# Adjacency scatter of the last graph layer: completion counting and number of scatters in flight

A Trainium2 kernel in raw Bass, reviewed for correctness before it was run.

## The reference

~~~python
import numpy as np
import jax
import jax.numpy as jnp
def _softmax(x, axis=-1):
    return jax.nn.softmax(x, axis=axis)
def _gelu(x):
    return jax.nn.gelu(x, approximate=True)
def _silu(x):
    return jax.nn.silu(x)
def _sigmoid(x):
    return jax.nn.sigmoid(x)
def _layernorm(x, axis=-1, eps=1e-05):
    m = jnp.mean(x, axis=axis, keepdims=True)
    v = jnp.var(x, axis=axis, keepdims=True)
    return (x - m) / jnp.sqrt(v + eps)
def _scatter_add(tgt, idx, src, axis=0):
    return tgt.at[idx].add(src)
def _segment_sum(src, seg, n):
    return jax.ops.segment_sum(src, seg, n)
kernel_name = 'mk_gnn_preln_d4_gnn_r8_5c6352'
def setup_inputs(seed: int=0):
    np.random.seed(seed)
    _w = jnp.asarray
    def _rec_inputs():
        import jax
        import jax.numpy as jnp
        _gk = jax.random.key(seed)
        x = -0.0001126 + 1 * jax.random.normal(jax.random.fold_in(_gk, 1), (3750, 256), jnp.float32)
        _s = jax.random.randint(jax.random.fold_in(_gk, 2), (30000,), 0, 3750, jnp.int32)
        _d = jax.random.randint(jax.random.fold_in(_gk, 3), (30000,), 0, 3750, jnp.int32)
        _loop = jnp.arange(3750, dtype=jnp.int32)
        src = jnp.concatenate([_s, _d, _loop])
        dst = jnp.concatenate([_d, _s, _loop])
        _o = jnp.argsort(dst, stable=True)
        src = src[_o]
        dst = dst[_o]
        edge_attr_64 = 0.000279952 + 1.00013 * jax.random.normal(jax.random.fold_in(_gk, 13), (63750, 64), jnp.float32)
        edge_type_8 = jax.random.randint(jax.random.fold_in(_gk, 15), (63750,), 0, 8, jnp.int32)
        return (x, src, dst, edge_attr_64, edge_type_8)
    x, src, dst, edge_attr_64, edge_type_8 = _rec_inputs()
    def _L0_gnn_setup():
        import jax, jax.numpy as jnp
        import numpy as np
        N_NODES = 3750
        N_EDGES = 60000
        IN_FEAT = 256
        OUT_FEAT = 256
        N_RELS = 8
        N_HEADS = 4
        HEAD_DIM = OUT_FEAT // N_HEADS
        LEAKY_SLOPE = 0.2
        key = jax.random.key(seed)
        ks = jax.random.split(key, 8)
        inputs = jax.random.normal(ks[0], (N_NODES, IN_FEAT), dtype=jnp.float32)
        conv_weights = jax.random.normal(ks[1], (N_RELS, N_HEADS, IN_FEAT, HEAD_DIM), dtype=jnp.float32) * (1.0 / np.sqrt(IN_FEAT))
        attn_l = jax.random.normal(ks[2], (N_RELS, N_HEADS, HEAD_DIM), dtype=jnp.float32) * 0.1
        attn_r = jax.random.normal(ks[3], (N_RELS, N_HEADS, HEAD_DIM), dtype=jnp.float32) * 0.1
        h_bias = jax.random.normal(ks[4], (OUT_FEAT,), dtype=jnp.float32) * 0.02
        edge_src = jax.random.randint(ks[5], (N_EDGES,), 0, N_NODES, dtype=jnp.int32)
        edge_dst = jax.random.randint(ks[6], (N_EDGES,), 0, N_NODES, dtype=jnp.int32)
        edge_type = jax.random.randint(ks[7], (N_EDGES,), 0, N_RELS, dtype=jnp.int32)
        return {'inputs': inputs, 'conv_weights': conv_weights, 'attn_l': attn_l, 'attn_r': attn_r, 'h_bias': h_bias, 'edge_src': edge_src, 'edge_dst': edge_dst, 'edge_type': edge_type}
    _L0_gnn_all = _L0_gnn_setup()
    _L0_gnn_in = {k: v for k, v in _L0_gnn_all.items() if k in ('conv_weights', 'attn_l', 'attn_r', 'h_bias')}
    del _L0_gnn_all
    def _L1_gnn_setup():
        import jax, jax.numpy as jnp
        import numpy as np
        N_NODES = 12500
        N_EDGES = 400000
        IN_CH = 256
        N_CLUSTERS = 10
        def _gcn_conv(h, W, bias, edge_index, n_nodes):
            h = h @ W
            loop = jnp.arange(n_nodes, dtype=edge_index.dtype)
            src = jnp.concatenate([edge_index[0], loop])
            dst = jnp.concatenate([edge_index[1], loop])
            deg = jax.ops.segment_sum(jnp.ones_like(dst, dtype=h.dtype), dst, num_segments=n_nodes)
            dinv = jnp.where(deg > 0, jax.lax.rsqrt(deg), 0.0)
            norm = dinv[src] * dinv[dst]
            msg = h[src] * norm[:, None]
            out = jax.ops.segment_sum(msg, dst, num_segments=n_nodes)
            return out + bias
        key = jax.random.key(seed)
        k1, k2, k3, k4 = jax.random.split(key, 4)
        x = jax.random.normal(k1, (N_NODES, IN_CH), dtype=jnp.float32)
        edge_index = jax.random.randint(k2, (2, N_EDGES), 0, N_NODES, dtype=jnp.int64)
        batch = jnp.zeros((N_NODES,), dtype=jnp.int64)
        W = jax.random.normal(k3, (IN_CH, N_CLUSTERS), dtype=jnp.float32) * (1.0 / np.sqrt(IN_CH))
        bias = jnp.zeros((N_CLUSTERS,), dtype=jnp.float32)
        cluster_emb = jax.random.normal(k4, (N_CLUSTERS, IN_CH), dtype=jnp.float32) * 0.1
        return {'x': x, 'edge_index': edge_index, 'batch': batch, 'W': W, 'bias': bias, 'cluster_emb': cluster_emb}
    _L1_gnn_all = _L1_gnn_setup()
    _L1_gnn_in = {k: v for k, v in _L1_gnn_all.items() if k in ('W', 'bias', 'cluster_emb')}
    del _L1_gnn_all
    def _L2_gnn_setup():
        import jax, jax.numpy as jnp
        import numpy as np
        N = 12500
        E = 40000
        CIN = 256
        EDIM = 64
        EEMB = 256
        H = 1024
        LN_EPS = 1e-05
        def _ln(x, g, b):
            m = jnp.mean(x, axis=-1, keepdims=True)
            v = jnp.var(x, axis=-1, keepdims=True)
            return (x - m) * jax.lax.rsqrt(v + LN_EPS) * g + b
        key = jax.random.key(seed)
        ks = jax.random.split(key, 16)
        def w(k, i, o):
            return (jax.random.normal(k, (i, o), jnp.float32) / np.sqrt(i)).astype(jnp.float32)
        return {'x': jax.random.normal(ks[0], (N, CIN), jnp.float32), 'edge_index': jax.random.randint(ks[1], (2, E), 0, N, dtype=jnp.int64), 'edge_attr': jax.random.normal(ks[2], (E, EDIM), jnp.float32), 'eps': jnp.float32(0.0), 'ee_w1': w(ks[3], EDIM, EEMB), 'ee_b1': jnp.zeros((EEMB,), jnp.float32), 'ee_w2': w(ks[4], EEMB, CIN), 'ee_b2': jnp.zeros((CIN,), jnp.float32), 'w1': w(ks[5], CIN, H), 'b1': jnp.zeros((H,), jnp.float32), 'g1': jnp.ones((H,), jnp.float32), 'be1': jnp.zeros((H,), jnp.float32), 'w2': w(ks[6], H, H), 'b2': jnp.zeros((H,), jnp.float32), 'g2': jnp.ones((H,), jnp.float32), 'be2': jnp.zeros((H,), jnp.float32), 'w3': w(ks[7], H, CIN), 'b3': jnp.zeros((CIN,), jnp.float32), 'bn_g': jnp.ones((CIN,), jnp.float32), 'bn_b': jnp.zeros((CIN,), jnp.float32)}
    _L2_gnn_all = _L2_gnn_setup()
    _L2_gnn_in = {k: v for k, v in _L2_gnn_all.items() if k in ('eps', 'ee_w1', 'ee_b1', 'ee_w2', 'ee_b2', 'w1', 'b1', 'g1', 'be1', 'w2', 'b2', 'g2', 'be2', 'w3', 'b3', 'bn_g', 'bn_b')}
    del _L2_gnn_all
    def _L3_gnn_setup():
        import jax, jax.numpy as jnp
        import numpy as np
        EPS = 1e-05
        N_NODES = 1250
        N_EDGES = 40000
        D_IN = 256
        D_OUT = 256
        key = jax.random.key(seed)
        k_x, k_e, k_wl, k_bl, k_wr = jax.random.split(key, 5)
        x = jax.random.normal(k_x, (N_NODES, D_IN), dtype=jnp.float32)
        edge_index = jax.random.randint(k_e, (2, N_EDGES), 0, N_NODES, dtype=jnp.int64)
        gamma = jnp.ones((D_IN,), dtype=jnp.float32)
        beta = jnp.zeros((D_IN,), dtype=jnp.float32)
        s = 1.0 / np.sqrt(D_IN)
        W_l = jax.random.uniform(k_wl, (D_OUT, D_IN), dtype=jnp.float32, minval=-s, maxval=s)
        b_l = jax.random.uniform(k_bl, (D_OUT,), dtype=jnp.float32, minval=-s, maxval=s)
        W_r = jax.random.uniform(k_wr, (D_OUT, D_IN), dtype=jnp.float32, minval=-s, maxval=s)
        return {'x': x, 'edge_index': edge_index, 'gamma': gamma, 'beta': beta, 'W_l': W_l, 'b_l': b_l, 'W_r': W_r}
    _L3_gnn_all = _L3_gnn_setup()
    _L3_gnn_in = {k: v for k, v in _L3_gnn_all.items() if k in ('gamma', 'beta', 'W_l', 'b_l', 'W_r')}
    del _L3_gnn_all
    return {'x': x, 'src': src, 'dst': dst, 'edge_attr_64': edge_attr_64, 'edge_type_8': edge_type_8, 'L0_gnn_conv_weights': _L0_gnn_in['conv_weights'], 'L0_gnn_attn_l': _L0_gnn_in['attn_l'], 'L0_gnn_attn_r': _L0_gnn_in['attn_r'], 'L0_gnn_h_bias': _L0_gnn_in['h_bias'], 'L1_gnn_W': _L1_gnn_in['W'], 'L1_gnn_bias': _L1_gnn_in['bias'], 'L1_gnn_cluster_emb': _L1_gnn_in['cluster_emb'], 'L2_gnn_eps': _L2_gnn_in['eps'], 'L2_gnn_ee_w1': _L2_gnn_in['ee_w1'], 'L2_gnn_ee_b1': _L2_gnn_in['ee_b1'], 'L2_gnn_ee_w2': _L2_gnn_in['ee_w2'], 'L2_gnn_ee_b2': _L2_gnn_in['ee_b2'], 'L2_gnn_w1': _L2_gnn_in['w1'], 'L2_gnn_b1': _L2_gnn_in['b1'], 'L2_gnn_g1': _L2_gnn_in['g1'], 'L2_gnn_be1': _L2_gnn_in['be1'], 'L2_gnn_w2': _L2_gnn_in['w2'], 'L2_gnn_b2': _L2_gnn_in['b2'], 'L2_gnn_g2': _L2_gnn_in['g2'], 'L2_gnn_be2': _L2_gnn_in['be2'], 'L2_gnn_w3': _L2_gnn_in['w3'], 'L2_gnn_b3': _L2_gnn_in['b3'], 'L2_gnn_bn_g': _L2_gnn_in['bn_g'], 'L2_gnn_bn_b': _L2_gnn_in['bn_b'], 'L3_gnn_gamma': _L3_gnn_in['gamma'], 'L3_gnn_beta': _L3_gnn_in['beta'], 'L3_gnn_W_l': _L3_gnn_in['W_l'], 'L3_gnn_b_l': _L3_gnn_in['b_l'], 'L3_gnn_W_r': _L3_gnn_in['W_r']}
def reference(x, src, dst, edge_attr_64, edge_type_8, L0_gnn_conv_weights, L0_gnn_attn_l, L0_gnn_attn_r, L0_gnn_h_bias, L1_gnn_W, L1_gnn_bias, L1_gnn_cluster_emb, L2_gnn_eps, L2_gnn_ee_w1, L2_gnn_ee_b1, L2_gnn_ee_w2, L2_gnn_ee_b2, L2_gnn_w1, L2_gnn_b1, L2_gnn_g1, L2_gnn_be1, L2_gnn_w2, L2_gnn_b2, L2_gnn_g2, L2_gnn_be2, L2_gnn_w3, L2_gnn_b3, L2_gnn_bn_g, L2_gnn_bn_b, L3_gnn_gamma, L3_gnn_beta, L3_gnn_W_l, L3_gnn_b_l, L3_gnn_W_r):
    import jax
    import jax.numpy as jnp
    def _L0_gnn_ref(inputs, conv_weights, attn_l, attn_r, h_bias, edge_src, edge_dst, edge_type):
        import jax, jax.numpy as jnp
        import numpy as np
        N_NODES = 3750
        N_EDGES = 60000
        IN_FEAT = 256
        OUT_FEAT = 256
        N_RELS = 8
        N_HEADS = 4
        HEAD_DIM = OUT_FEAT // N_HEADS
        LEAKY_SLOPE = 0.2
        feat_all = jnp.einsum('ni,rhid->rnhd', inputs, conv_weights)
        feat_src_e = feat_all[edge_type, edge_src]
        feat_dst_e = feat_all[edge_type, edge_dst]
        el = jnp.sum(feat_src_e * attn_l[edge_type], axis=-1)
        er = jnp.sum(feat_dst_e * attn_r[edge_type], axis=-1)
        e = jax.nn.leaky_relu(el + er, negative_slope=LEAKY_SLOPE)
        m = jax.ops.segment_max(e, edge_dst, num_segments=N_NODES)
        ex = jnp.exp(e - m[edge_dst])
        denom = jax.ops.segment_sum(ex, edge_dst, num_segments=N_NODES)
        alpha = ex / denom[edge_dst]
        h = jax.ops.segment_sum(alpha[..., None] * feat_src_e, edge_dst, num_segments=N_NODES)
        h = h.reshape(N_NODES, OUT_FEAT) + h_bias
        return h
    def _L1_gnn_ref(x, edge_index, batch, W, bias, cluster_emb):
        import jax, jax.numpy as jnp
        import numpy as np
        N_NODES = 12500
        N_EDGES = 400000
        IN_CH = 256
        N_CLUSTERS = 10
        def _gcn_conv(h, W, bias, edge_index, n_nodes):
            h = h @ W
            loop = jnp.arange(n_nodes, dtype=edge_index.dtype)
            src = jnp.concatenate([edge_index[0], loop])
            dst = jnp.concatenate([edge_index[1], loop])
            deg = jax.ops.segment_sum(jnp.ones_like(dst, dtype=h.dtype), dst, num_segments=n_nodes)
            dinv = jnp.where(deg > 0, jax.lax.rsqrt(deg), 0.0)
            norm = dinv[src] * dinv[dst]
            msg = h[src] * norm[:, None]
            out = jax.ops.segment_sum(msg, dst, num_segments=n_nodes)
            return out + bias
        n_nodes = x.shape[0]
        h = x + jnp.sum(cluster_emb, axis=0)
        logits = _gcn_conv(h, W, bias, edge_index, n_nodes)
        s = jax.nn.softmax(logits, axis=1)
        p = s @ cluster_emb
        return x + p
    def _L2_gnn_ref(x, edge_index, edge_attr, eps, ee_w1, ee_b1, ee_w2, ee_b2, w1, b1, g1, be1, w2, b2, g2, be2, w3, b3, bn_g, bn_b):
        import jax, jax.numpy as jnp
        import numpy as np
        N = 12500
        E = 40000
        CIN = 256
        EDIM = 64
        EEMB = 256
        H = 1024
        LN_EPS = 1e-05
        def _ln(x, g, b):
            m = jnp.mean(x, axis=-1, keepdims=True)
            v = jnp.var(x, axis=-1, keepdims=True)
            return (x - m) * jax.lax.rsqrt(v + LN_EPS) * g + b
        n = x.shape[0]
        sl = jnp.arange(n, dtype=edge_index.dtype)
        ei = jnp.concatenate([edge_index, jnp.stack([sl, sl], axis=0)], axis=1)
        ea = jnp.concatenate([edge_attr, jnp.zeros((n, edge_attr.shape[1]), edge_attr.dtype)], axis=0)
        src, dst = (ei[0], ei[1])
        e = jax.nn.relu(ea @ ee_w1 + ee_b1) @ ee_w2 + ee_b2
        msg = x[src] + e
        agg = jax.ops.segment_sum(msg, dst, num_segments=n)
        h = (1.0 + eps) * x + agg
        h = jax.nn.relu(_ln(h @ w1 + b1, g1, be1))
        h = jax.nn.relu(_ln(h @ w2 + b2, g2, be2))
        y = h @ w3 + b3
        out = x + y
        out = _ln(out, bn_g, bn_b)
        return jax.nn.relu(out)
    def _L3_gnn_ref(x, edge_index, gamma, beta, W_l, b_l, W_r):
        import jax, jax.numpy as jnp
        import numpy as np
        EPS = 1e-05
        N_NODES = 1250
        N_EDGES = 40000
        D_IN = 256
        D_OUT = 256
        mu = jnp.mean(x, axis=-1, keepdims=True)
        var = jnp.mean(jnp.square(x - mu), axis=-1, keepdims=True)
        h = (x - mu) * jax.lax.rsqrt(var + EPS) * gamma + beta
        h = jax.nn.relu(h)
        src, dst = (edge_index[0], edge_index[1])
        n = h.shape[0]
        msg = h[src]
        summed = jax.ops.segment_sum(msg, dst, num_segments=n)
        deg = jax.ops.segment_sum(jnp.ones((src.shape[0],), dtype=h.dtype), dst, num_segments=n)
        agg = summed / jnp.maximum(deg, 1.0)[:, None]
        return agg @ W_l.T + b_l + h @ W_r.T
    edge_index = jnp.stack([src, dst])
    batch0 = jnp.zeros((3750,), jnp.int32)
    h = jnp.maximum(_layernorm(x, axis=-1), 0.0)
    x = x + _L0_gnn_ref(h, L0_gnn_conv_weights, L0_gnn_attn_l, L0_gnn_attn_r, L0_gnn_h_bias, src, dst, edge_type_8)
    h = jnp.maximum(_layernorm(x, axis=-1), 0.0)
    x = x + _L1_gnn_ref(h, edge_index, batch0, L1_gnn_W, L1_gnn_bias, L1_gnn_cluster_emb)
    h = jnp.maximum(_layernorm(x, axis=-1), 0.0)
    x = x + _L2_gnn_ref(h, edge_index, edge_attr_64, L2_gnn_eps, L2_gnn_ee_w1, L2_gnn_ee_b1, L2_gnn_ee_w2, L2_gnn_ee_b2, L2_gnn_w1, L2_gnn_b1, L2_gnn_g1, L2_gnn_be1, L2_gnn_w2, L2_gnn_b2, L2_gnn_g2, L2_gnn_be2, L2_gnn_w3, L2_gnn_b3, L2_gnn_bn_g, L2_gnn_bn_b)
    h = jnp.maximum(_layernorm(x, axis=-1), 0.0)
    x = x + _L3_gnn_ref(h, edge_index, L3_gnn_gamma, L3_gnn_beta, L3_gnn_W_l, L3_gnn_b_l, L3_gnn_W_r)
    return x
_drawn_inputs = setup_inputs
def setup_inputs(seed=0):
    import zlib
    import numpy as np
    out = dict(_drawn_inputs(seed))
    spreads = {'L1_gnn_bias': (0.0, 2.0),
     'L2_gnn_ee_b1': (0.0, 0.468),
     'L2_gnn_ee_b2': (0.0, 0.293),
     'L2_gnn_b1': (0.0, 2.0),
     'L2_gnn_g1': (1.0, 0.2),
     'L2_gnn_be1': (0.0, 0.336),
     'L2_gnn_b2': (0.0, 0.304),
     'L2_gnn_g2': (1.0, 0.2),
     'L2_gnn_be2': (0.0, 0.375),
     'L2_gnn_b3': (0.0, 0.1),
     'L2_gnn_bn_g': (1.0, 0.2),
     'L2_gnn_bn_b': (0.0, 0.1),
     'L3_gnn_gamma': (1.0, 0.2),
     'L3_gnn_beta': (0.0, 0.52)}
    factors = {'L0_gnn_h_bias': 2.868,
     'L1_gnn_W': 7.094,
     'L1_gnn_cluster_emb': 3.139,
     'L3_gnn_b_l': 3.859}
    for name, (base, spread) in spreads.items():
        noise = np.random.default_rng([zlib.crc32(name.encode()), seed]).standard_normal(out[name].shape)
        drawn = base * np.exp(spread * noise) if base else spread * noise
        out[name] = jnp.asarray(drawn.astype(out[name].dtype))
    for name, factor in factors.items():
        out[name] = (out[name] * factor).astype(out[name].dtype)
    return out
~~~

## The kernel before

This version passed the check below.

Parts that the change does not touch are left out, as marked.

~~~python
from contextlib import ExitStack
import concourse.bass as bass
from concourse import mybir
P = 128
F32 = mybir.dt.float32
BF16 = mybir.dt.bfloat16
I32 = mybir.dt.int32
ALU = mybir.AluOpType
ACT = mybir.ActivationFunctionType
AX = mybir.AxisListType.X
DVE = mybir.EngineType.DVE
PE = mybir.EngineType.PE
BIG = 1e30
LN_EPS = 1e-5
class Steps:
    def __init__(self, eng, sem):
        self.eng, self.sem, self.n, self.u, self.per = eng, sem, 0, None, 0
    def __call__(self, ins):
        self.n += 1
        ins.then_inc(self.sem, 1)
        self.eng.wait_ge(self.sem, self.n if self.u is None else self.u * self.per + self.n)
    def enter(self, u, per):
# ... lines 23 to 26 left out
def gnn(nc, x, src, dst, edge_attr, edge_type, conv_w, attn_l, attn_r, h_bias, gcn_w, gcn_b, cluster,
        eps, ee_w1, ee_b1, ee_w2, ee_b2, w1, b1, g1, be1, w2, b2, g2, be2, w3, b3, bn_g, bn_b,
        gamma, beta, w_l, b_l, w_r, out):
    N, D = x.shape
    E = src.shape[0]
    R, H, _, DH = conv_w.shape
    RH = R * H
    K = gcn_w.shape[1]
    HID = w1.shape[1]
    ED = edge_attr.shape[1]
    KH = HID // P
    NT = -(-N // P)
    NJ = NT // 2
    NTAIL = N - (NT - 1) * P
    NPAD = NT * P
    LB, LT = 4, 125
    T = LB * LT
    IT = T // 10
    IL = IT // 2
    EFULL = E // P
    ETAIL = E - EFULL * P
    AW = NPAD + 40
    assert D == 2 * P and R * D == 2048 and NT % 2 == 0 and AW >= N + P and T * P >= E and EFULL == T - 2
    RW = D + H
    NB = 20
    NS = T // NB
    HB_ = H * NB
    assert NS * NB == T and R * RW * 2 + 4096 <= 8256
    PAD_DST = 8000.0
    feat_d = nc.dram_tensor("feat_d", (NPAD, R * RW), F32).ap()
    y_d = nc.dram_tensor("y_d", (NPAD, K), F32).ap()
    h2_d = nc.dram_tensor("h2_d", (NPAD, D), F32).ap()
    AD = 512 + NPAD
    TR = T - 1
    a_d = nc.dram_tensor("a_d", (NPAD, AD), BF16).ap()
    rel_d = nc.dram_tensor("rel_d", (T * P,), BF16).ap()
    with ExitStack() as ctx:
        def sb(name, shape, dt=F32):
            return ctx.enter_context(nc.sbuf_tensor(name, shape, dt))
        def sem(name):
            return ctx.enter_context(nc.semaphore(name))
        PS = ctx.enter_context(nc.psum_tensor("PS", [P, 8, 512], F32))
        X = sb("X", [P, NT, D])
        SUMS = sb("SUMS", [P, 5, AW])
        SL = sb("SL", [P, 10, D])
        OHB = sb("OHB", [P, 1280])
        AL = sb("AL", [P, 2048])
        BG = sb("BG", [P, 15872])
        DREL = sb("DREL", [P, T + 5])
        IDXST = sb("IDXST", [P, T], I32)
        IDXS = sb("IDXS", [P, T], I32)
        BASE = sb("BASE", [1, T], I32)
        VAL = sb("VAL", [P, T], BF16)
        IDENT = sb("IDENT", [P, P])
        IOTA = sb("IOTA", [P, P])
        IOTP = sb("IOTP", [P, 2])
        EPSC = sb("EPSC", [P, 1])
        W1A = sb("W1A", [ED + 1, D])
        EW2 = sb("EW2", [P, 2, D])
        GW = sb("GW", [P, 2, K])
        CE = sb("CE", [K, D])
        CW = sb("CW", [P, K])
        GB = sb("GB", [P, K])
        STAT = sb("STAT", [P, 2, 12])
        XST = sb("XST", [P, NT, 6])
        MV = sb("MV", [P, NT, 2])
        RS = sb("RS", [P, NT])
        NBI = sb("NBI", [P, NT])
        DG = sb("DG", [P, NT])
        COL = sb("COL", [P, 16])
        COL8 = sb("COL8", [P, 4, KH])
        SM = sb("SM", [P, 2, 8])
        YM = sb("YM", [P, 2, 8])
        QC = sb("QC", [LT, 4, LB])
        QI = sb("QI", [LT, 2, LB], I32)
        ONES = sb("ONES", [P, P])
        ACC, HS = SUMS[:, 0:3, :], SUMS[:, 3:5, :]
        AG = SUMS[:, 1:3, :]
        DEG = SUMS[:, 0, :]
        B2C, B1C, CSUM, CB2, SC2 = COL[:, 0:2], COL[:, 2:4], COL[:, 4:6], COL[:, 6:8], COL[:, 8:9]
        ACF = ACC.rearrange("p a n -> p (a n)")
        HSF = HS.rearrange("p a n -> p (a n)")
        SLF = SL[:, :, :].rearrange("p a n -> p (a n)")
        WALL = ACF[:, 0:4096].rearrange("p (c n) -> p c n", c=2)
        ATT = ACF[:, 4096:8192].rearrange("p (i n) -> p i n", i=2)
        STAGE = ACF[:, 4096:4096 + 2 * R * RW].rearrange("p (i r n) -> p i r n", i=2, r=R)
        D80 = ACF[0:HB_, 8256:8256 + NS * P].bitcast(I32).rearrange("p (b e) -> p b e", e=P)
        TF, STF = (HSF[0:LT, 5280 + 512 * i:5792 + 512 * i] for i in range(2))
        RELQ = HSF[0:LT, 6304:6560].bitcast(BF16)
        KFR, KBR, JNR = (HSF[0:1, 5280 + 264 * i:5544 + 264 * i].bitcast(BF16)[:, 0:NS * (NB + 1)]
                         .rearrange("o (b k) -> o b k", b=NS) for i in range(3))
        DI, SI, TI = (SLF[0:LT, 512 * i:512 * i + 512].bitcast(I32) for i in range(3))
        DF, SF = (SLF[0:LT, 1536 + 512 * i:2048 + 512 * i] for i in range(2))
        RELF = SLF[0:LT, 0:512]
        TM = HSF[:, 0:T * R].rearrange("p (t r) -> p t r", r=R)
        OHT = HSF[:, 4000:5280].bitcast(BF16).rearrange("p (h q e) -> p h q e", h=2, q=2)
        ELS = HSF[:, 6560:6560 + NT * RH].rearrange("p (t r) -> p t r", r=RH)
        CONT = SLF[0:HB_, 0:1614].bitcast(BF16)[:, 0:NS * (P + 1)].rearrange("p (b e) -> p b e", b=NS)
        HB = SLF[:, 1664:1664 + D]
        EXT = SLF[:, 1920:1920 + 2 * NB * (H + 1)].rearrange("p (i k c) -> p i k c", i=2, k=NB)
        SEL = SLF[0:HB_, 2120:2504].rearrange("p (c n) -> p c n", c=3)
        ET = HSF[:, 0:HB_]
        FS, MX, GX = (HSF[0:HB_, 128 + P * i:256 + P * i] for i in range(3))
        ARG, EXS = HSF[0:HB_, 512:513 + P], HSF[0:HB_, 704:705 + P]
        SFR, SBR, KF4, KB4 = (HSF[0:1, 896 + 128 * i:896 + 128 * i + H * (NB + 1)] for i in range(4))
        CFB = HSF[0:1, 1408:1408 + 2 * HB_].rearrange("o (i n) -> o i n", i=2)
        RDN = HSF[:, 1600:1600 + NT * H].rearrange("p (t h) -> p t h", h=H)
        KEY, MULT = HSF[:, 1760:1760 + T], HSF[:, 2260:2260 + T]
        ZRO = HSF[:, 2816:2816 + AD // 4].bitcast(BF16)
        TCOL = HSF[:, 4000:4000 + T]
        IDXA = HSF[:, 4500:4500 + T].bitcast(I32)
        SAME = HSF[:, 5000:5128].bitcast(BF16).rearrange("p (i n) -> p i n", i=2)
        BROW = OHB[0:1, 320:320 + T]
        RING = BG[:, 0:3 * NB * RW].rearrange("p (i k n) -> p i k n", i=3, k=NB)
        HT = BG[:, 0:2 * NPAD].rearrange("p (c n) -> p c n", c=2)
        SA = BG[:, 2 * NPAD:15872]
        RB = SA[:, 6144:6784].bitcast(BF16).rearrange("p (h e) -> p h e", h=2)
        QR = SA[0:1, 6784:6784 + T].bitcast(I32)
        TMP = OHB[:, 0:10 * RH].rearrange("p (h n) -> p h n", h=2)
        ER = SA[:, 2048:2048 + NT * RH]
        ERB = SA[:, 3200:3200 + (NT + 1) * 3 * RH // 2].bitcast(BF16)
        AW_ = SA[:, 3072:3200].rearrange("p (c n) -> p c n", c=2)
        JR, WR, KR, LR = (BG[0:1, 512 * i:512 * i + T + 1] for i in range(4))
        HTR = BG[:, 15360:15872].rearrange("p (i c n) -> p i c n", i=2, c=2)
        CSR = AL[:, D:2 * D].rearrange("p (c n) -> p c n", c=2)
        OH = OHB[:, :].rearrange("p (k n) -> p k n", k=10)
        EA = AL[:, 0:320].rearrange("p (k n) -> p k n", k=5)
        EAT = AL[0:ED + 1, 320:960].rearrange("p (k n) -> p k n", k=5)
        Y = AL[:, 960:960 + NT * K].rearrange("p (t k) -> p t k", k=K)
        HM = [BG[:, 15104:15616], AL[:, 1260:1772], BG[:, 15616:15872]]
        Z = AL[:, 1260:1260 + NT * K].rearrange("p (t k) -> p t k", k=K)
        ZM = AL[:, 1560:1560 + NT]
# ... lines 159 to 161 left out
        BR = [BG[:, 13312:14336], BG[:, 12288:13312]]
        SLOTS = [SL, BG[:, 10240:12800].rearrange("p (k n) -> p k n", k=10)]
        STRS = [SLF[0:K, 0:20 * P], BG[0:K, 10240:10240 + 10 * P]]
        B3R, GNR, BNR = (BG[:, 14336 + D * i:14336 + D * (i + 1)] for i in range(3))
        ZR = AL[:, :].rearrange("p (i n) -> p i n", i=2)
        H1T = SLF[:, 0:2048].rearrange("p (i c n) -> p i c n", i=2, c=KH)
        HIN = OHB[:, 0:512].rearrange("p (i c n) -> p i c n", i=2, c=2)
        H2R = OHB[:, 512:1024].rearrange("p (i n) -> p i n", i=2)
        WRAW = HSF[:, 0:1024].rearrange("p (w o n) -> p w o n", w=2, o=2)
        WLR = HSF[:, 1024:2048].rearrange("p (w c n) -> p w c n", w=2, c=2)
        HALL = BG[:, 0:NT * D].rearrange("p (t n) -> p t n", n=D)
        VB = OHB[:, 0:1024].rearrange("p (c n) -> p c n", c=2)
        AR = [(SLF[:, 512 * k:512 * k + 512] if k < 5 else AL[:, 512 * k - 2560:512 * k - 2048]).bitcast(BF16)
              for k in range(7)]
        AF = [BG[:, 7680 + 1024 * k:8704 + 1024 * k] for k in range(7)]
        GROUPS = [(1024 * g, min(1024, AD - 1024 * g)) for g in range(-(-AD // 1024))]
        GMR, BTR, BLR = (HSF[:, 2048 + D * i:2048 + D * (i + 1)] for i in range(3))
        S = {}
# ... lines 180 to 183 left out
        AGG_BANKS = [0, 1, 3, 7]
        gath = [sem(f"gathered{k}") for k in range(4)]
        rows_in = [sem(f"rows_in{k}") for k in range(3)]
        PE_MARKS = {n: i + 1 for i, n in enumerate((
            "cw_ps", "base_ps", "f0_den", "n1_ps", "cb2_ps", "f1_tp", "w3_ps"))}
        DVE_MARKS = {n: i + 1 for i, n in enumerate((
# ... lines 190 to 194 left out
        PS_E = PS[0:HB_, 2, 0:P]
        PS_IOTA = PS[:, 2, P:2 * P]
        PS_FIRST, PS_LAST = (PS[0:1, 4, i * H * (NB + 1):(i + 1) * H * (NB + 1)] for i in range(2))
        PS_CARRY = PS[0:HB_, 5, 0:2]
        PS_EX = PS[:, 6, 0:HB_]
        PS_RESC = PS[:, 6, 128:131]
        def gathered(eng, g, w, b, h):
            eng.wait_ge(gath[2 * b + h], 5 * 16 * (IL * (g - 2) + w + 1))
        def sum_bank(g, t):
            return AGG_BANKS[t % 4]
# ... lines 205 to 207 left out
            ins.then_inc(s(name), 1)
            eng.wait_ge(s(name), value)
        def pairs(eng, step=None, per=0):
            assert NJ % 3 == 0
            first = step.n if step else 0
            with eng.Fori(0, NJ // 3) as w:
                for b in range(3):
                    if step:
                        step.enter(3 * w + b, per)
                    yield 3 * w + b
                    if step:
                        assert step.n - first == per
                        step.n = first
            if step:
                step.n, step.u = first + NJ * per, None
        def ring_size(l):
            return 20 if l == 2 else 10
        def ring(l, t):
            k = t % ring_size(l)
            return SLOTS[k // 10][:, k % 10, :]
        def bc(ap, shape):
            return ap.broadcast_to(shape)
        def rows(d, t):
            return d[bass.ds(t * P, P), :]
        block = ctx.enter_context(nc.Block())
        @block.sync
        def _(sp):
            def load(dst_ap, src_ap, name):
                sp.dma_start(dst_ap, src_ap).then_inc(s(name), 16)
            def row(ap, n):
                return ap.partition_broadcast(n)
            sp.wait_ge(s("edge_pads"), 4)
            for a, t in ((dst, DI), (src, SI), (edge_type, TI)):
                v = t.rearrange("t (b e) -> t b e", b=LB)
                load(v[:, 0:LB - 1, :], a[0:(LB - 1) * LT * P].rearrange("(b t e) -> t b e", b=LB - 1, e=P), "edges_in")
                n = EFULL - (LB - 1) * LT
                load(v[0:n, LB - 1, :], a[(LB - 1) * LT * P:EFULL * P].rearrange("(t e) -> t e", e=P), "edges_in")
                load(v[n:n + 1, LB - 1, 0:ETAIL], a[EFULL * P:E].rearrange("(o e) -> o e", o=1), "edges_in")
            for h in range(H):
                nb = (NS - 1) * NB
                k = EFULL - nb
                load(D80[h * NB:(h + 1) * NB, 0:NS - 1, :], dst[0:nb * P].rearrange("(b t e) -> t b e", b=NS - 1, e=P), "dst_in")
                load(D80[h * NB:h * NB + k, NS - 1, :], dst[nb * P:EFULL * P].rearrange("(t e) -> t e", e=P), "dst_in")
                load(D80[h * NB + k:h * NB + k + 1, NS - 1, 0:ETAIL], dst[EFULL * P:E].rearrange("(o e) -> o e", o=1),
                     "dst_in")
            load(X[:, 0:NT - 1, :], x[0:(NT - 1) * P, :].rearrange("(t p) d -> p t d", p=P), "x_in")
            sp.wait_ge(s("x_tail_zero"), 1)
            load(X[0:NTAIL, NT - 1, :], x[(NT - 1) * P:N, :], "x_in")
            for c in range(2):
                load(WALL[:, c, :].rearrange("p (r d) -> p r d", r=RH),
                     conv_w.rearrange("r h i d -> i (r h) d")[c * P:(c + 1) * P], "conv_in")
            load(ATT[:, 0, :], row(attn_l.rearrange("r h d -> (r h d)"), P), "conv_in")
            load(ATT[:, 1, :], row(attn_r.rearrange("r h d -> (r h d)"), P), "conv_in")
            with nc.allow_non_contiguous_dma(reason="small weight columns"):
                load(W1A[0:ED, :], ee_w1, "small_in")
                load(W1A[ED:ED + 1, :], ee_b1.rearrange("(o n) -> o n", o=1), "small_in")
                load(EW2[:, :, :], ee_w2.rearrange("(c p) n -> p c n", p=P), "small_in")
                load(GW[:, :, :], gcn_w.rearrange("(c p) n -> p c n", p=P), "small_in")
                load(CE[:, :], cluster, "small_in")
                load(GB[:, :], row(gcn_b, P), "small_in")
                load(B2C, ee_b2.rearrange("(c p) -> p c", p=P), "small_in")
                load(B1C, ee_b1.rearrange("(c p) -> p c", p=P), "small_in")
                load(SC2, eps.partition_broadcast(P), "small_in")
                for c in range(2):
                    load(ZR[:, 0, c * K:(c + 1) * K], cluster.rearrange("k (c p) -> c p k", p=P)[c], "small_in")
                for i, a in enumerate((g1, be1, g2, be2)):
                    load(COL8[:, i, :], a.rearrange("(c p) -> p c", p=P), "small_in")
            sp.wait_ge(s("dve_mark"), DVE_MARKS["relq_ready"])
            load(rel_d.rearrange("(b t e) -> t b e", b=LB, e=P), RELQ.rearrange("t (b e) -> t b e", b=LB), "rel_out")
            sp.wait_ge(s("n0_tp"), NT)
            load(HB, row(h_bias, P), "hb_in")
            sp.wait_ge(s("rel_out"), 16)
            with sp.Fori(0, IT) as u:
                for h in range(2):
                    sp.wait_ge(s("oht_ready"), 2 * u + h + 1)
                    load(RB[:, h, :], rel_d[bass.ds((10 * u + 5 * h) * P, 5 * P)].partition_broadcast(P), f"rb_in{h}")
            sp.wait_ge(s("zero_ready"), 1)
            for t in range(NT):
                sp.wait_ge(s("agg_ps"), 20 + 15 * t)
                load(rows(a_d, t).rearrange("p (a n) -> p a n", a=2), bc(ZRO.unsqueeze(1), [P, 2, AD // 2]), "a_zero")
            sp.wait_ge(s("dve_mark"), DVE_MARKS["y_ready"])
            load(y_d.rearrange("(t p) k -> p t k", p=P), Y, "y_out")
            load(W1S, w1.rearrange("(c p) n -> p c n", p=P), "mlp_in")
            load(W2S, w2.rearrange("(c p) n -> p c n", p=P), "mlp_in")
            for t, a in ((BR[0], b1), (B3R, b3), (GNR, bn_g), (BNR, bn_b)):
                load(t, row(a, P), "mlp_in")
            ea_even = edge_attr[0:EFULL * P, :].rearrange("(v q p) f -> p v q f", q=2, p=P)
            def edge_rows(par, u, last):
                sp.wait_ge(s("ea_used"), IT * par + u + 1)
                load(EA[:, 0:4, :], ea_even[:, bass.ds(5 * u, 4), par, :], "ea_in")
                if not last:
                    load(EA[:, 4:5, :], ea_even[:, bass.ds(5 * u + 4, 1), par, :], "ea_in")
                elif par == 0:
                    load(EA[0:ETAIL, 4, :], edge_attr[EFULL * P:E, :], "ea_in")
                else:
                    load(EA[:, 4, :], ea_even[:, 5 * u + 3, par, :], "ea_in")
            sp.wait_ge(s("f0_done"), NT)
            with sp.Fori(0, IT - 1) as u:
                edge_rows(0, u, False)
            edge_rows(0, IT - 1, True)
            for q in range(NT // 5):
                sp.wait_ge(s("n2_hr"), 5 * q + 5)
                k = 5 * q % 10
                load(h2_d[5 * q * P:5 * (q + 1) * P, :].rearrange("(t p) d -> p t d", p=P),
                     SLOTS[q // 2 % 2][:, k:k + 5, :], f"h2_out{min(q, 2)}")
            with sp.Fori(0, IT - 1) as u:
                edge_rows(1, u, False)
            edge_rows(1, IT - 1, True)
            sp.wait_ge(s("agg_ps"), 3 * T + 20)
            load(BR[1], row(b2, P), "mlp_late")
            load(W3S, w3.rearrange("(c p) n -> p c n", p=P), "mlp_late")
            for j in pairs(sp):
                for i in range(2):
                    sp.wait_ge(s(f"h2r_free{i}"), j + 1)
                    load(H2R[:, i, :], rows(h2_d, 2 * j + i), f"h2r_in{i}")
            for i in range(2):
                sp.wait_ge(s(f"m_y{i}"), NJ)
            for w, a in ((0, w_l), (1, w_r)):
                load(WRAW[:, w, :, :], a.rearrange("(o p) n -> p o n", p=P), "l3_in")
            for t, a in ((GMR, gamma), (BTR, beta), (BLR, b_l)):
                load(t, row(a, P), "l3_in")
            for i in range(2):
                sp.wait_ge(s(f"h2r_free{i}"), NJ + 1)
            sp.wait_ge(s("a_set"), 16 * TR)
            for g, (c0, w) in enumerate(GROUPS):
                for t in range(NT):
                    n = NT * g + t
                    if n >= len(AR):
                        sp.wait_ge(s("a_cast"), n - len(AR) + 1)
                    sp.dma_start(AR[n % len(AR)][:, 0:w], a_d[t * P:(t + 1) * P, c0:c0 + w])                        .then_inc(landed[n % len(AR)], 16)
            for q in range(NT // 5):
                sp.wait_ge(s("o_ready"), 5 * q + 5)
                n = 5 if q < NT // 5 - 1 else 4
                load(out[5 * q * P:(5 * q + n) * P, :].rearrange("(t p) d -> p t d", p=P), X[:, 5 * q:5 * q + n, :], "out")
            load(out[(NT - 1) * P:N, :], X[0:NTAIL, NT - 1, :], "out")
            sp.wait_ge(s("out"), 16 * (NT // 5 + 1))
            for i in range(2):
                sp.wait_ge(s(f"stage_out{i}"), 16 * NJ)
            sp.wait_ge(s("y_out"), 16)
        @block.gpsimd
        def _(pool):
            step = Steps(pool, s("pool_steps"))
            step(pool.memset(IDENT[:, :], 0.0))
            pool.affine_select(out=IDENT[:, :], in_=IDENT[:, :], compare_op=ALU.not_equal, fill=1.0, base=0,
                               pattern=[[-1, P]], channel_multiplier=1).then_inc(s("const_ready"), 1)
            pool.iota(IOTA[:, :], pattern=[[1, P]], base=0, channel_multiplier=0,
                      allow_small_or_imprecise_dtypes=True).then_inc(s("const_ready"), 1)
            pool.iota(IOTP[:, :], pattern=[[P, 2]], base=0, channel_multiplier=1,
                      allow_small_or_imprecise_dtypes=True).then_inc(s("const_ready"), 1)
            def gather(g, table, width):
                for t in range(T):
                    if t % 5 == 0:
                        pool.wait_ge(s("agg_ps"), T * (g - 1) + t + 5)
                    pool.indirect_dma_start(
                        SLOTS[t // 10 % 2][:, t % 10, 0:width], None, table,
                        bass.IndirectOffsetOnAxis(ap=IDXS[:, t:t + 1], axis=0),
                    ).then_inc(gath[t // 5 % 4], 16)
            def gather_feat(table):
                for t in range(T):
                    if t % 5 == 0 and t >= 3 * NB:
                        pool.wait_ge(s("agg_ps"), t - 3 * NB + 5 + 20)
                    pool.indirect_dma_start(
                        RING[:, t // NB % 3, t % NB, :], None, table,
                        bass.IndirectOffsetOnAxis(ap=IDXST[:, t:t + 1], axis=0),
                    ).then_inc(rows_in[t // NB % 3], 16)
            pool.wait_ge(s("n0_tp"), NT)
            step(pool.memset(SEL, 0.0))
            step(pool.affine_select(out=SEL[:, 0, :], in_=SEL[:, 0, :], compare_op=ALU.not_equal, fill=1.0, base=NB,
                                    pattern=[[-NB, P]], channel_multiplier=1))
            for c in range(2):
                v = SEL[:, 1 + c, :].rearrange("p (h n) -> p h n", h=2)
                step(pool.affine_select(out=v, in_=v, compare_op=ALU.not_equal, fill=1.0, base=-2 * NB * c,
                                        pattern=[[-NB, 2], [0, DH]], channel_multiplier=1))
            pool.memset(EXT, 1.0).then_inc(s("sel_ready"), 1)
            pool.wait_ge(s("dve_mark"), DVE_MARKS["er_all"])
            step(pool.iota(TCOL, pattern=[[1, T]], base=0, channel_multiplier=0, allow_small_or_imprecise_dtypes=True))
            pool.memset(ZRO, 0.0).then_inc(s("zero_ready"), 1)
            pool.wait_ge(s("idx_ready"), 2)
            for i in range(2):
                pool.wait_ge(s(f"stage_out{i}"), 16 * NJ)
            gather_feat(feat_d.rearrange("n (r d) -> (n r) d", r=R))
            pool.wait_ge(s("y_out"), 16)
            gather(2, y_d, K)
            pool.wait_ge(s("h2_out0"), 16)
            pool.wait_ge(s("h2_out1"), 16)
            pool.wait_ge(s("h2_out2"), 16 * (NT // 5 - 2))
            pool.wait_ge(s("n2_tp"), NT)
            gather(3, h2_d, D)
            pool.wait_ge(s("a_zero"), 16 * NT)
            pool.wait_ge(s("dve_mark"), DVE_MARKS["adj_ready"])
            for t in range(TR):
                pool.indirect_dma_start(
                    a_d.rearrange("n (w o) -> (n w) o", o=1), bass.IndirectOffsetOnAxis(ap=IDXST[:, t:t + 1], axis=0),
                    VAL[:, t:t + 1], None,
                ).then_inc(s("a_set"), 16)
            for i in range(2):
                pool.wait_ge(s(f"m_y{i}"), NJ)
                pool.wait_ge(s(f"m_hin{i}"), NJ)
            pool.memset(AG, 0.0).then_inc(s("acc_zero"), 1)
        @block.scalar
        def _(act):
            step = Steps(act, s("act_steps"))
            def rstd(l):
                act.wait_ge(s("norm_stats"), l + 1)
                act.activation(RS[:, :], MV[:, :, 1], ACT.Sqrt, bias=EPSC[:, 0:1]).then_inc(s("norm_sqrt"), 1)
                act.wait_ge(s("norm_scale"), l + 1)
            def norm_ring(l):
                rstd(l)
                n = ring_size(l)
                for t in range(NT):
                    if t >= n:
                        act.wait_ge(s(("n0_tp", "n1_used", "n2_tp")[l]), t - n + 1)
                    if l == 2 and t >= n and t % 5 == 0:
                        act.wait_ge(s(f"h2_out{(t - n) // 5}"), 16)
                    act.activation(ring(l, t), X[:, t, :], ACT.Relu, scale=RS[:, t:t + 1],
                                   bias=NBI[:, t:t + 1]).then_inc(s(f"n{l}_hr"), 1)
            norm_ring(0)
            act.wait_ge(s("small_in"), 16 * 15)
            act.activation(B1C, B1C, ACT.Relu).then_inc(s("b1_relu"), 1)
            act.wait_ge(s("elr_done"), 2 * 4)
            for t in range(NT):
                i = t % 2
                if t >= 2:
                    act.wait_ge(s(f"stage_out{i}"), 16 * (t // 2))
                act.activation(STAGE[:, i, :, D:RW], ELS[:, t, :].rearrange("p (r h) -> p r h", r=R),
                               ACT.Copy).then_inc(s("tab_el"), 1)
                for q in range(4):
                    act.wait_ge(s("tab_ps"), 4 * t + q + 1)
                    act.activation(STAGE[:, i, 2 * q:2 * q + 2, 0:D], PS[:, 4 + q, :].rearrange("p (r n) -> p r n", r=2),
                                   ACT.Copy).then_inc(s("tab_free"), 1)
                act.wait_ge(s("tab_free"), 4 * t + 8)
                act.wait_ge(s("tab_el"), t + 1)
                act.dma_start(rows(feat_d, t), STAGE[:, i, :, :].rearrange("p r n -> p (r n)")).then_inc(s(f"stage_out{i}"), 16)
            for i in range(2):
                act.wait_ge(s(f"stage_out{i}"), 16 * NJ)
            act.wait_ge(s("cont_ready"), 1)
            act.activation(ACF, bc(EPSC[:, 0:1], [P, 3 * AW]), ACT.Copy, scale=0.0).then_inc(s("acc_zero"), 1)
            def soft_exp(b):
                act.wait_ge(s("e_shift"), b + 1)
                act.activation(EXS, ARG, ACT.Exp).then_inc(s("e_exp"), 1)
            def soft_take(b):
                act.wait_ge(s("ex_ps"), b + 1)
                act.activation(EXT[:, b % 2, :, 1:H + 1].rearrange("p k h -> p h k"),
                               PS_EX.rearrange("p (h k) -> p h k", h=H), ACT.Copy).then_inc(s("ex_sb"), 1)
            act.wait_ge(s("sel_ready"), 1)
            soft_exp(0)
            soft_take(0)
            for b in range(NS):
                act.wait_ge(s("ex_sb"), b + 1)
                for k in range(NB):
                    if b + 1 < NS and k == 13:
                        soft_exp(b + 1)
                    for q in range(H):
                        v = RING[:, b % 3, k, q * DH:(q + 1) * DH]
                        last = act.activation(v, v, ACT.Copy, scale=EXT[:, b % 2, k, 1 + q:2 + q])
                    last.then_inc(s("msg_ready"), 1)
                    if b + 1 < NS and k == 18:
                        soft_take(b + 1)
            for c in range(8):
                act.wait_ge(s("deg_ps"), c + 1)
                n = min(512, AW - 512 * c)
                act.activation(DEG[:, 512 * c:512 * c + n], PS[:, 4 + c % 4, 0:n], ACT.Copy).then_inc(s("deg_sb"), 1)
            act.wait_ge(s("dve_mark"), DVE_MARKS["dg_in"])
            act.activation(DG[:, :], DG[:, :], ACT.Sqrt, bias=1.0).then_inc(s("dg_sqrt"), 1)
            norm_ring(1)
            def edge_hidden(par):
                with act.Fori(0, IT) as u:
                    n = IT * par + u
                    act.wait_ge(s("ea_used"), n + 2)
                    act.activation(EAT[0:ED, 0:4, :], PS[0:ED, 2, :].rearrange("p (k n) -> p k n", k=4), ACT.Copy)
                    act.activation(EAT[0:ED, 4, :], PS[0:ED, 6, D:D + P], ACT.Copy).then_inc(s("ea_t"), 1)
                    for q in range(3):
                        act.wait_ge(s("hid_ps"), 3 * n + q + 1)
                        act.activation(HM[q], PS[:, 4 + q, 0:512 if q < 2 else D], ACT.Relu).then_inc(s("hid_ready"), 1)
            edge_hidden(0)
            act.wait_ge(s("dve_mark"), DVE_MARKS["z_shift"])
            act.activation(Z, Z, ACT.Exp).then_inc(s("z_exp"), 1)
            act.wait_ge(s("dve_mark"), DVE_MARKS["z_soft"])
            for q in range(-(-NT // 4)):
                n = min(4, NT - 4 * q)
                act.wait_ge(s("g1_tp"), q + 1)
                act.activation(STRS[q // 5][:, (q % 5) * 4 * P:((q % 5) * 4 + n) * P], PS[0:K, q % 4, 0:n * P],
                               ACT.Copy).then_inc(s("g1_st"), 1)
            norm_ring(2)
            edge_hidden(1)
            def hidden_norm(i, j, l):
                n = 2 * j + l + 1
                act.wait_ge(s(f"m_var{i}"), n)
                act.activation(SM[:, i, 2:3], SM[:, i, 1:2], ACT.Sqrt, bias=EPSC[:, 0:1]).then_inc(s(f"m_sqrt{i}"), 1)
                act.wait_ge(s(f"m_scale{i}"), n)
                act.activation(ZR[:, i, :], ZR[:, i, :], ACT.Identity, scale=SM[:, i, 3:4],
                               bias=SM[:, i, 4:5]).then_inc(s(f"m_z{i}"), 1)
            def hidden_relu(i, j, l):
                act.wait_ge(s(f"m_t{i}"), 2 * j + l + 1)
                for c in range(KH):
                    last = act.activation(H1T[:, i, c, :], PS[:, 4 + 2 * i + c // 4, (c % 4) * P:(c % 4 + 1) * P],
                                          ACT.Relu, scale=COL8[:, 2 * l, c:c + 1], bias=COL8[:, 2 * l + 1, c:c + 1])
                last.then_inc(s(f"m_h{i}"), 1)
            def dense_pair(j, more):
                hidden_relu(0, j, 0)
                hidden_norm(1, j, 0)
                hidden_relu(1, j, 0)
                hidden_norm(0, j, 1)
                hidden_relu(0, j, 1)
                hidden_norm(1, j, 1)
                hidden_relu(1, j, 1)
                if more:
                    hidden_norm(0, j + 1, 0)
                for i in range(2):
                    act.wait_ge(s(f"y_var{i}"), j + 1)
                    act.activation(YM[:, i, 2:3], YM[:, i, 1:2], ACT.Sqrt, bias=EPSC[:, 0:1]).then_inc(s(f"y_sqrt{i}"), 1)
            hidden_norm(0, 0, 0)
            with act.Fori(0, NJ - 1) as j:
                dense_pair(j, True)
            dense_pair(NJ - 1, False)
            rstd(3)
            for i in range(2):
                act.wait_ge(s(f"m_y{i}"), NJ)
# ... lines 526 to 532 left out
            def adjacent_cast(g, t):
                n, w = NT * g + t, GROUPS[g][1]
                k = n % len(AR)
                act.wait_ge(landed[k], before[k] + 16 * (n // len(AR) + 1))
                if n >= len(AF):
                    act.wait_ge(s("a_used"), n - len(AF) + 1)
                act.activation(AF[n % len(AF)][:, 0:w], AR[k][:, 0:w], ACT.Copy).then_inc(s("a_cast"), 1)
            def self_columns(t):
                act.wait_ge(s("n3_tp"), t + 1)
# ... lines 542 to 547 left out
            for t in range(NT):
                self_columns(t)
                if t + 2 < NT:
                    adjacent_cast(0, t + 2)
            for g in range(1, len(GROUPS)):
                for t in range(NT):
                    adjacent_cast(g, t)
        @block.tensor
        def _(pe):
# ... lines 557 to 666 left out
            SOFT_PE = {2: soft_turn, 5: soft_ends, 8: soft_carry, 15: soft_back}
# ... lines 668 to 672 left out
            def edge_sums(g, par=None, beside=None):
# ... lines 674 to 716 left out
                NEXT_HIDDEN = {4: 0, 7: 1, 9: 2}
# ... lines 718 to 734 left out
                if beside:
                    with pe.Fori(0, NJ) as w:
                        step_pair(w, False, beside)
                with pe.Fori(first, IL - 1) as w:
                    step_pair(w, False)
                step_pair(IL - 1, True)
            pe.wait_ge(s("added"), T + 10)
            for t in range(NT):
# ... lines 743 to 780 left out
            NQ = -(-NT // 4)
# ... lines 782 to 881 left out
            def adjacent(g, t):
# ... lines 883 to 887 left out
                for c in range(2):
                    for o in range(0, w, 512):
                        m = min(512, w - o)
                        last = pe.matmul(PS[:, 4 * (g % 2) + 2 * c + o // 512, 0:m], HALL[:, t, c * P:(c + 1) * P],
                                         AF[n % len(AF)][:, o:o + m], start=(t == 0), stop=(t == NT - 1))
                last.then_inc(s("a_used"), 1)
            for t in range(NT):
                self_turn(t)
                adjacent(0, t)
                self_product(t)
            for g in range(1, len(GROUPS)):
                for t in range(NT):
                    adjacent(g, t)
            pe.wait_ge(s("d_free"), len(GROUPS))
            for t in range(NT):
                pe.wait_ge(s("o_mean"), t // 5 + 1)
# ... lines 904 to 910 left out
        def _(dve):
# ... lines 912 to 1104 left out
            SOFT_DVE = {0: soft_in, 3: soft_local, 6: soft_rows, 9: soft_shift}
# ... lines 1106 to 1130 left out
            def edge_adds(g, par=None, beside=None):
# ... lines 1132 to 1165 left out
                if beside:
                    with dve.Fori(0, NJ) as w:
                        step_pair(w, beside)
                with dve.Fori(NJ if beside else 0, IL) as w:
                    step_pair(w)
                dve.wait_ge(s("added"), T * g + 10)
# ... lines 1172 to 1334 left out
            for g, (c0, w) in enumerate(GROUPS):
                dve.wait_ge(s("a_used"), NT * (g + 1))
                v = PS[:, 4 * (g % 2):4 * (g % 2) + 4, :].rearrange("p (c a) n -> p c (a n)", c=2)
                if g == 0:
# ... lines 1339 to 1341 left out
                    for b in range(NS):
# ... lines 1343 to 1345 left out
                        for k in range(NB):
                            n = NB * b + k
                            if n < TR:
                                a = AG[:, :, bass.ds(base[k], 1)]
                                step(tt(a, a, VB[:, :, n:n + 1], ALU.add))
# ... lines 1351 to 1362 left out
_INS = ['x', 'src', 'dst', 'edge_attr_64', 'edge_type_8', 'L0_gnn_conv_weights', 'L0_gnn_attn_l', 'L0_gnn_attn_r',
# ... lines 1364 to 1367 left out
_OUTS = [((3750, 256), 'float32')]
def kernel(**inputs):
# ... lines 1370 to 1375 left out
    for name in _INS:
        a = _np.ascontiguousarray(inputs[name]).reshape(_np.shape(inputs[name]) or (1,))
        arrays[f"in_{name}_dram"] = a
        args.append(nc.dram_tensor(f"in_{name}_dram", a.shape, _mybir.dt.from_np(a.dtype), kind="ExternalInput").ap())
    for i, (shape, dtype) in enumerate(_OUTS):
        dt = _mybir.dt.from_np(_np.dtype(dtype))
        args.append(nc.dram_tensor(f"out_{i}_dram", shape, dt, kind="ExternalOutput").ap())
    gnn(nc, *args)
    r = _run(nc, [arrays], core_ids=[0])
    got = tuple(r.results[0][f"out_{i}_dram"] for i in range(len(_OUTS)))
    return got[0]
~~~

## The change

The adjacency matrix for the last layer is built by 499 indirect scatters from the Pool queue into `a_d`, which until now all counted on one semaphore, `a_set`. The change spreads the scatters over the four gather semaphores `gath[0..3]`, whose counts stand at a known value once the last gather pass is over. Each scatter from the fifth on waits for the scatter four places earlier, so at most four are in flight. The sync engine then waits for the exact final count on each of the four before it reads `a_d` back.

~~~diff
--- before.py
+++ after.py
@@ -327,9 +327,10 @@
             for t, a in ((GMR, gamma), (BTR, beta), (BLR, b_l)):
                 load(t, row(a, P), "l3_in")
             for i in range(2):
                 sp.wait_ge(s(f"h2r_free{i}"), NJ + 1)
-            sp.wait_ge(s("a_set"), 16 * TR)
+            for k in range(4):
+                sp.wait_ge(gath[k], 2 * 5 * 16 * IL + 16 * len(range(k, TR, 4)))
             for g, (c0, w) in enumerate(GROUPS):
                 for t in range(NT):
                     n = NT * g + t
                     if n >= len(AR):
@@ -395,12 +396,14 @@
             gather(3, h2_d, D)
             pool.wait_ge(s("a_zero"), 16 * NT)
             pool.wait_ge(s("dve_mark"), DVE_MARKS["adj_ready"])
             for t in range(TR):
+                if t >= 4:
+                    pool.wait_ge(gath[t % 4], 2 * 5 * 16 * IL + 16 * (t // 4))
                 pool.indirect_dma_start(
                     a_d.rearrange("n (w o) -> (n w) o", o=1), bass.IndirectOffsetOnAxis(ap=IDXST[:, t:t + 1], axis=0),
                     VAL[:, t:t + 1], None,
-                ).then_inc(s("a_set"), 16)
+                ).then_inc(gath[t % 4], 16)
             for i in range(2):
                 pool.wait_ge(s(f"m_y{i}"), NJ)
                 pool.wait_ge(s(f"m_hin{i}"), NJ)
             pool.memset(AG, 0.0).then_inc(s("acc_zero"), 1)
~~~

## The check

The check is the build for the chip, then a run in the instruction-level simulator with its race detector on. The run must end, and the outputs must be finite and agree with the reference within bounds. The ways it can end:

A. it passes
B. a data race: two accesses to the same memory (SBUF, PSUM or DRAM) that nothing orders, a PSUM bank conflict among them
C. a semaphore race: a wait that different increments can meet, or an increment or clear that is not ordered with a wait and can change what the wait sees
D. deadlock or hang: instructions wait on each other for ever, whether the build finds the cycle, the simulator stops, or the run times out
E. NaN or inf turns up in an output or on the way
F. wrong values: finite, but they differ from the reference by more than the check allows
G. a read of memory that was never written or still holds another tile's data, or an access out of bounds
H. the build refuses the kernel: no space, an operand or instruction that the hardware rules do not allow, or a check of the builder such as low-precision accumulation
I. the chip stops the program with an error

## The review, before the run

**Base value.** T = 500, IT = 50 and IL = 25. `gather(g, ...)` adds 16 to `gath[t // 5 % 4]`, so each semaphore receives 25 blocks of five DMAs, 2000 per pass. `gather_feat` counts on `rows_in`. Two passes give 4000, which equals `2 * 5 * 16 * IL`. Safe.

**Pool's throttle.** At t, `gath[t % 4]` has been given 4000 from gathers plus 16·(t // 4) from earlier scatters. The wait asks for exactly that total, so nothing later can fill it. Safe, and no deadlock: every increment it needs has already been issued.

**Sync's final wait.** TR = 499, so the lengths of `range(k, TR, 4)` are 125, 125, 125 and 124. The targets 6000, 6000, 6000 and 5984 are the full totals. All scatters have landed before `a_d` is loaded into `AR`. Safe.

**Scatter data.** `IDXST`, `VAL` and the `a_zero` wait are untouched, and the addresses are those of the version that passed. Values, shapes and numerics do not change.

**The other waiters on `gath`.** Consumers of gather 3 use `eng.wait_ge(gath[2 * b + h], 5 * 16 * (IL * (g - 2) + w + 1))`. For g = 3 and w = 24 the target is 4000 on each of the four semaphores. That is sound only if no increment beyond the first 4000 can arrive before the wait is met.

Until now this held. A gather block waits for `agg_ps` at `T * (g - 1) + t + 5`, with 20 counts standing before the tiles. Block t therefore starts after tile t−16 is consumed, which includes the previous block on the same semaphore. Gather 3 at t = 0 waits for 1005, which means tiles 480–484 of gather 2 are consumed. Each new block is thus ordered after the wait on the old one.

The scatters have no such wait. The last gather block, t = 495, waits for `agg_ps` ≥ 1500, so only tiles up to 479 of pass 3 are known to be consumed. Blocks 96 to 99 (tiles 480–499), one on each of `gath[0..3]`, may still be in flight. Pool next waits for `a_zero`, whose issue is paced by `agg_ps` ≤ 455 in the first pass, and for the mark `adj_ready`.

The line that sets `adj_ready` is not shown. However, `KEY`, `MULT`, `TCOL`, `IDXA` and `SAME` all lie in `HSF`, the storage of `HS`. That storage appears to hold the hidden-edge sums from pass 2 on. The mark is therefore almost certainly set between the end of `gather_feat` and pass 2, and it says nothing about the end of pass 3.

Scatters 0 to 3 skip the new wait because of `if t >= 4`. Each adds 16 to one of the four semaphores at once. With four of the five gathers of block 96 landed, `gath[0]` is 3984. Scatter 0 then brings it to 4000, and the consumer's wait passes while the fifth gather may still be writing its slot in `SLOTS`. Sharing the Pool queue does not help: the Trainium skill, "DMA: Bandwidth & Descriptors", says that DMAs of one engine are not ordered in completion, and warns that two in flight on one semaphore can satisfy each other's wait.

With the separate `a_set` this overlap was harmless. A Pool wait for 4000 on each `gath[k]` alone would not fully order the consumers' waits either. Scatter 0 should wait until pass 3 is consumed, for example `agg_ps` ≥ 3·T + 20.

**Least trust:** scatters 0–3, which increment semaphores that still have an open wait for 4000. The detector should report the unordered increment and wait. A report on the slot data is less likely, and wrong values need an actual reordering in the simulator.

Chances: A 13%, B 8%, C 74%, D 1%, E 1%, F 1%, G 1%, H 1%, I 0%.

Forecast: C

## The result

The version failed with a semaphore race.

~~~text
SemaphoreRace: Pool (I-5500) increments semaphore 100:gathered0 from 4000 to 4016 and is not ordered after PE (I-24485)'s wait for it >= 4000, which can be met by Pool (I-5435) (incremented it to 3936), Pool (I-5438) (incremented it to 3952), Pool (I-5441) (incremented it to 3968), Pool (I-5444) (incremented it to 3984), Pool (I-5447) (incremented it to 4000) and also by Pool (I-5438) (incremented it to 3952), Pool (I-5441) (incremented it to 3968), Pool (I-5444) (incremented it to 3984), Pool (I-5447) (incremented it to 4000) and this update: on hardware the wait may pass after either.
~~~

## The repair

A later version passed the same check. Against the failing version:

~~~diff
--- before.py
+++ after.py
@@ -389,18 +389,19 @@
             gather_feat(feat_d.rearrange("n (r d) -> (n r) d", r=R))
             pool.wait_ge(s("y_out"), 16)
             gather(2, y_d, K)
             pool.wait_ge(s("h2_out0"), 16)
             pool.wait_ge(s("h2_out1"), 16)
             pool.wait_ge(s("h2_out2"), 16 * (NT // 5 - 2))
             pool.wait_ge(s("n2_tp"), NT)
             gather(3, h2_d, D)
             pool.wait_ge(s("a_zero"), 16 * NT)
+            pool.wait_ge(s("agg_ps"), 3 * T + 20)
             pool.wait_ge(s("dve_mark"), DVE_MARKS["adj_ready"])
             for t in range(TR):
                 if t >= 4:
                     pool.wait_ge(gath[t % 4], 2 * 5 * 16 * IL + 16 * (t // 4))
                 pool.indirect_dma_start(
                     a_d.rearrange("n (w o) -> (n w) o", o=1), bass.IndirectOffsetOnAxis(ap=IDXST[:, t:t + 1], axis=0),
                     VAL[:, t:t + 1], None,
                 ).then_inc(gath[t % 4], 16)
             for i in range(2):
~~~

## Why

The scatters reuse four semaphores on which PE can still have an open wait. At the end of gather pass 3 each `gath[k]` has been given 2 · 5 · 16 · 25 = 4000.

The last consumer of each semaphore in pass 3 waits through `eng.wait_ge(gath[2 * b + h], 5 * 16 * (IL * (g - 2) + w + 1))`. With g = 3 and w = 24 that is 80 · 50 = 4000, which is the wait the tool names.

On `gathered0` the last five gathers are tiles 480 to 484: 480 // 5 = 96, and 96 % 4 = 0. They raise the count from 3920 through 3936, 3952, 3968 and 3984 to 4000, which are the five Pool instructions listed. The next increment on that semaphore is scatter 0, through `.then_inc(gath[t % 4], 16)`. It is the step "from 4000 to 4016".

Scatter 0 has no wait on `gath`, because of `if t >= 4`. The waits in front of it do not order it after PE either. The last gather block, t = 495, waits for `agg_ps` ≥ 500 · 2 + 495 + 5 = 1500. With 20 counts ahead of the tiles, that covers pass 3 only up to tile 479. The `a_zero` and `adj_ready` waits add nothing that reaches PE's wait, as the message shows.

So 3920 plus any four of the five gathers plus scatter 0 also makes 4000. The tool's second set is one such case: it leaves out the increment to 3936 and ends with "this update". PE's wait could pass with one gather of the block not yet landed.

The repair adds `pool.wait_ge(s("agg_ps"), 3 * T + 20)` before the scatter loop. The value 1520 is 20 plus all 1500 tiles of the three passes, and the sync engine already waits for it before loading `b2`. PE's consumption of the last tiles lies behind its four waits for 4000, so every scatter increment now comes after them. This cures the fault: while a wait for 4000 is open, only gathers can fill it. The place before `adj_ready` does not matter.

The throttle for `t >= 4`, the sync engine's four final waits and the choice of four semaphores are unchanged in the repair. Apart from the throttle's exemption of scatters 0 to 3, they have no part in the fault beyond the sharing itself.

Several things are not settled. The tool reports only `gathered0`; the same arithmetic holds for scatters 1 to 3 on the other three, but no report shows it. The PE lines that increment `agg_ps` and the line that sets `adj_ready` are left out above, so their places are inferred from the counts and from the message.

Applying the throttle to scatters 0 to 3 too, as a wait for 4000, would put each scatter after all five gathers and rule out the second set. Whether the checker accepts that is not run. Four semaphores kept for the scatters alone would also avoid the sharing; not run.

## On a chip

It could do harm on a chip: the Trainium skill, "DMA: Bandwidth & Descriptors", says that DMAs issued by one engine are not ordered in completion and reports stale data when two in flight shared a semaphore. PE could then multiply a slot of `SLOTS` whose last gather had not landed and give wrong sums without an error. No chip run is shown, so how often this would happen is open.

## The review in hindsight

The review named the fault and the letter. The deciding step was to leave the new waits, which all balance, and ask who else waits on `gath`. It worked out the consumers' last target of 4000 and set it against Pool's last throttle, `agg_ps` ≥ 1500, which covers tiles only up to 479. Its example, 3984 plus scatter 0 making 4000, is the tool's second set in kind. The wait it proposed, `agg_ps` ≥ 3·T + 20, is the line of the repair.

One point rested on less, and one left something out. That `adj_ready` comes before pass 2 was inferred from the overlay of `HSF`; the message bears out only that it does not order the scatter.

The remark that "A Pool wait for 4000 on each `gath[k]` alone would not fully order the consumers' waits either" is literally true. It leaves out, however, that such a wait would already stop a scatter from standing in for a missing gather; whether the checker accepts it is not run.

## What to carry to other kernels

When increments are moved onto a semaphore that already has users, list every earlier wait on it, on every engine, and show that each of them has passed before the first new increment can arrive or, for a `wait_ge`, that no new increment can stand in for one that it counts. Totals that balance at the new waits do not show this. Look hardest at the first trips that a throttle exempts, such as `if t >= 4`, and remember that one issuing queue does not order DMA completions.
